# A change to a kernel

A Trainium2 kernel in raw Bass. Each change is traced through the code before it is run; then its result is given, and at the end why.

## The inputs

From the reference program:

~~~python
kernel_name = 'mk_prb_d1_jaxref_r4_e43d69'
_drawn_inputs = setup_inputs
def setup_inputs(seed: int=0):
    np.random.seed(seed)
    _w = jnp.asarray
    def _L0_attn_setup():
        import jax, jax.numpy as jnp
        import numpy as np
        import math
        D_MODEL = 256
        NUM_HEADS = 16
        D_HEAD = D_MODEL // NUM_HEADS
        N_FREQ = D_HEAD // 2 + 1
        COMPRESSION_RATIO = 0.5
        def _spectral_filter(t, mask):
            tf = jnp.fft.rfft(t, axis=-1)
            tf = tf * mask
            return jnp.fft.irfft(tf, n=t.shape[-1], axis=-1).astype(t.dtype)
        key = jax.random.key(seed)
        k_x, k_qkv, k_out, k_b, k_m = jax.random.split(key, 5)
        B, S = (2, 512)
        x = jax.random.normal(k_x, (B, S, D_MODEL), dtype=jnp.float32)
        w_qkv = jax.random.normal(k_qkv, (D_MODEL, 3 * D_MODEL), dtype=jnp.float32) / math.sqrt(D_MODEL)
        w_out = jax.random.normal(k_out, (D_MODEL, D_MODEL), dtype=jnp.float32) / math.sqrt(D_MODEL)
        b_out = jax.random.normal(k_b, (D_MODEL,), dtype=jnp.float32) * 0.01
        init_logit = math.log(COMPRESSION_RATIO / (1.0 - COMPRESSION_RATIO))
        mask_logits = init_logit + 0.1 * jax.random.normal(k_m, (N_FREQ,), dtype=jnp.float32)
        return {'x': x, 'w_qkv': w_qkv, 'w_out': w_out, 'b_out': b_out, 'mask_logits': mask_logits}
    _L0_attn_in = _L0_attn_setup()
    def _L0_ffn_setup():
        import jax, jax.numpy as jnp
        import numpy as np
        import math
        BETA = 0.9
        THRESHOLD = 1.0
        NUM_STEPS = 5
        ALPHA = 2.0
        @jax.custom_vjp
        def spike_fn(u):
            return (u > 0).astype(u.dtype)
        def _spike_fwd(u):
            return (spike_fn(u), u)
        def _spike_bwd(u, g):
            s = jnp.pi / 2.0 * ALPHA * u
            return (g * (ALPHA / 2.0) / (1.0 + s * s),)
        spike_fn.defvjp(_spike_fwd, _spike_bwd)
        key = jax.random.key(seed)
        k1, k2, k3 = jax.random.split(key, 3)
        n_embd = 256
        x = jax.random.normal(k1, (4, 512, n_embd), dtype=jnp.float32)
        W_fc = jax.random.normal(k2, (4 * n_embd, n_embd), dtype=jnp.float32) / math.sqrt(n_embd)
        W_proj = jax.random.normal(k3, (n_embd, 4 * n_embd), dtype=jnp.float32) / math.sqrt(4 * n_embd)
        return {'x': x, 'W_fc': W_fc, 'W_proj': W_proj}
    _L0_ffn_in = _L0_ffn_setup()
    _d = {'L0_attn_x': _L0_attn_in['x'], 'L0_attn_w_qkv': _L0_attn_in['w_qkv'], 'L0_attn_w_out': _L0_attn_in['w_out'], 'L0_attn_b_out': _L0_attn_in['b_out'], 'L0_attn_mask_logits': _L0_attn_in['mask_logits'], 'L0_ffn_W_fc': _L0_ffn_in['W_fc'], 'L0_ffn_W_proj': _L0_ffn_in['W_proj']}
    _x0 = _d['L0_attn_x']
    _d['L0_attn_x'] = jax.random.normal(jax.random.fold_in(jax.random.key(seed), 1), (2, 2048, 256), dtype=_x0.dtype)
    del _x0
    return _d
def setup_inputs(seed=0):
    import zlib
    import numpy as np
    out = dict(_drawn_inputs(seed))
    spreads = {}
    factors = {'L0_attn_b_out': 7.009, 'L0_attn_mask_logits': 35.705}
    for name, (base, spread) in spreads.items():
        noise = np.random.default_rng([zlib.crc32(name.encode()), seed]).standard_normal(out[name].shape)
        drawn = base * np.exp(spread * noise) if base else spread * noise
        out[name] = jnp.asarray(drawn.astype(out[name].dtype))
    for name, factor in factors.items():
        out[name] = (out[name] * factor).astype(out[name].dtype)
    return out
~~~

## The kernel

This version passes the check below. Parts that the changes do not touch are left out, as marked.

~~~python
from contextlib import ExitStack
import numpy as np
import concourse.bass as bass
from concourse import mybir
P = 128
B, S, D = 2, 2048, 256
H, DH = 16, 16
F = 4 * D
NF = DH // 2 + 1
TOK = B * S
KC = D // P
NT = TOK // P
TB = S // P
BLK = 512
NB = TOK // BLK
KT = BLK // P
QB = 2 * H * DH // P
FC = F // P
HALF = S // 2
ROWS = 4 * DH + 2
UNITS = 2 * TB
STEPS = 2 * TB
LEAD = 8
# ... lines 24 to 36 stand in the diff
EPS = 1e-5
SCALE = float(DH) ** -0.5
F32 = mybir.dt.float32
F32R = mybir.dt.float32r
# ... lines 41 to 44 left out
def build(nc, x, wqk, wv, wout, bout, logits, wfc, wproj, basis, eye, out):
    with ExitStack() as ctx:
        def sb(name, shape, dt=F32):
            return ctx.enter_context(nc.sbuf_tensor(name, shape, dt))
        def sem(name):
            return ctx.enter_context(nc.semaphore(name))
        qk_dram = nc.dram_tensor("qk_scratch", [2, H, 2, DH, TOK], F32, kind="Internal").ap()
        zero_dram = nc.dram_tensor("zero_scratch", [2, S], F32, kind="Internal").ap()
        xnT = sb("xnT", [P, KC, TOK])
# ... lines 54 to 63 stand in the diff
        wproj_sb = sb("wproj_sb", [P, FC, D])
        wout_sb = sb("wout_sb", [P, KC, D])
        bout_sb = sb("bout_sb", [P, D])
        ident = sb("ident", [P, P])
        relu_sb = sb("relu_sb", [P, FC, P])
        hid_sb = sb("hid_sb", [P, FC, P])
        y_sb = sb("y_sb", [P, D])
        lif = sb("lif", [P, 7, D])
        o_sb = sb("o_sb", [P, 2, TB // 2, 32])
        o_scaled = sb("o_scaled", [P, TB // 2, 32])
        o_turned = [sb(f"o_turned{i}", [P, D]) for i in range(2)]
        pmax = sb("pmax", [P, TB, 4])
        nmax = sb("nmax", [P, 8])
        shift = sb("shift", [P, 32])
        shiftT = sb("shiftT", [P, 32])
# ... lines 79 to 93 left out
        at = NF * P
        wqk_raw = early[:, at:at + QB * D].rearrange("p (b d) -> p b d", b=QB)
        at += QB * D
        wqk_sb = early[:, at:at + KC * QB * P].rearrange("p (c e) -> p c e", c=KC)
        at += KC * QB * P
        wv_sb = early[:, at:at + KC * D].rearrange("p (c e) -> p c e", c=KC)
        at += KC * D
        filter_sb = early[:, at:at + P]
        assert at + 2 * P <= NT * D // 2
        filter_acc = [filter_sb, early[:, at + P:at + 2 * P]]
        ends = [xnT[:, t // 4, (t % 4) * KT * D:(t % 4 + 1) * KT * D].rearrange("p (k d) -> p k d", k=KT) for t in range(NB)]
        ring = ctx.enter_context(nc.psum_tensor("ring", [P, 3, HALF], F32))
        banks = ctx.enter_context(nc.psum_tensor("banks", [P, 2, BLK], F32))
        po, misc = banks[:, 0, :], banks[:, 1, :]
        even_slot, max_slot, odd_slot = (ring[:, k, :] for k in range(3))
# ... lines 109 to 121 stand in the diff
        logits_in = sem("logits_in")
        const_in = sem("const_in")
        wfc_in = sem("wfc_in")
        wproj_in = sem("wproj_in")
        late_in = sem("late_in")
        preset = sem("preset")
# ... lines 128 to 143 left out
        lo_done = sem("lo_done")
        stored = [[sem(f"stored{i}_{k}") for k in range(2)] for i in range(QB)]
        v_ready = sem("v_ready")
        v_taken = sem("v_taken")
# ... lines 148 to 155 stand in the diff
        shift_split = sem("shift_split")
        shift_blank = sem("shift_blank")
        shift_turned = sem("shift_turned")
        shift_in = sem("shift_in")
        score_ready = sem("score_ready")
        exp_done = sem("exp_done")
        pv_done = sem("pv_done")
        vst_ready = sem("vst_ready")
# ... lines 164 to 169 stand in the diff
        lif_step = sem("lif_step")
        lif_done = sem("lif_done")
        o_blank = sem("o_blank")
        out_turned = sem("out_turned")
        out_moved = [[sem(f"out_moved{b}_{half}") for half in range(2)] for b in range(B)]
        end_x = [sem(f"end_x{i}") for i in range(NB)]
# ... lines 176 to 182 left out
        def use(i, k):
            return USES * i + 2 + k
        DOWN, UP_A, UP_B = range(USES)
# ... lines 186 to 189 left out
        def _(sp):
            for k in range(KT):
                sp.dma_start(x_in[:, 0, k, :], x_blocks[0][:, k, :]).then_inc(first_x[k], 16)
            sp.dma_start(filt[:, 0, :], logits.partition_broadcast(P)).then_inc(logits_in, 16)
            sp.dma_start(ident[:], eye).then_inc(ident_in, 16)
            sp.dma_start(basis_sb, basis).then_inc(const_in, 16)
            sp.dma_start(wqk_raw, wqk).then_inc(const_in, 16)
            sp.dma_start(wv_sb, wv.rearrange("(c p) e -> p c e", p=P)).then_inc(const_in, 16)
            sp.dma_start(x_in[:, 1], x_blocks[1]).then_inc(x_landed[1], 16)
            sp.wait_ge(preset, 1)
            for r in range(2):
                for c in range(2):
                    sp.dma_start(zero_dram[r:r + 1, c * HALF:(c + 1) * HALF],
                                 probs[0:1, 3, :]).then_inc(zero_out, 16)
            def store_block(t):
                for w in range(QB):
                    g = w % 2
                    sp.wait_ge(lo_done, QB * t + w + 1 + QK_BANKS)
# ... lines 208 to 242 stand in the diff
                row, col = h * DH % P, b * S + half * HALF
                dst = attnT[row:row + DH, h * DH // P, col:col + HALF].rearrange("e (t j q) -> e t j q", j=4, q=32)
                for j in range(4):
                    src = o_turned[half][32 * j:32 * j + DH, :].rearrange("e (t q) -> e t q", q=32)
                    sp.dma_start(dst[:, :, j, :], src).then_inc(out_moved[b][half], 16)
            def load_first(piece):
                for w in range(QB):
                    for k in range(2):
                        sp.wait_ge(stored[w][k], 32 * (piece + 1))
                cols = slice(piece * HALF, (piece + 1) * HALF)
# ... lines 253 to 302 stand in the diff
            for i in range(1, 2 * (H - 1)):
                head(i // 2, i % 2)
            head(H - 1, 0)
            head(H - 1, 1, last=True)
            move_output(B * H - 1, 1)
            for t in range(NB):
                for part in ((slice(0, KT),) if t < NB - 1 else (slice(0, KT // 2), slice(KT // 2, KT))):
                    sp.wait_ge(end_sum, t + 1 + (part.start > 0))
                    sp.dma_start(out_blocks[t][:, part, :], ends[t][:, part, :]).then_inc(end_out, 16)
            sp.wait_ge(end_out, 16 * (NB + 1))
        @block.gpsimd
        def _(pool):
# ... lines 315 to 327 stand in the diff
            pool.sem_inc(mx_taken, 2)
            pool.sem_inc(exp_done, 2)
            pool.sem_inc(pv_done, PS)
            pool.sem_inc(squared, 2)
            for free in (v_taken, lif_done):
                pool.sem_inc(free, 1)
            with pool.Fori(0, NB // 2) as n:
                for p in range(2):
                    t = 2 * n + p
                    pool.wait_ge(xb_ready, t + 1)
                    pool.tensor_copy(xnT[:, :, bass.ds(t * BLK, BLK)], xb[:, p]).then_inc(xnt_copied, 1)
            def stage_v(h, b, after):
                pool.wait_ge(pv_done, after)
                pool.tensor_copy(vst[b][:, :, 0:DH],
                                 v_all[:, b * TB:(b + 1) * TB, bass.ds(h * DH, DH)]).then_inc(vst_ready, 1)
            pool.wait_ge(v_taken, NB + 1)
# ... lines 344 to 346 left out
            def square(tile, part, k):
                c = slice(part * FC // 2, (part + 1) * FC // 2)
                pool.wait_ge(misc_taken, use(tile - 1, k) + 1)
                pool.tensor_tensor(hid_sb[:, c], relu_sb[:, c], relu_sb[:, c], ALU.mult).then_inc(squared, 1)
            square(0, 0, UP_A)
            def head(h, b, last=False):
                i = 2 * h + b
                if not last:
                    stage_v(h + b, 1 - b, STEPS * i + PS)
                square(i, 1, UP_B)
                n = LIF_LINKS * i
                pool.wait_ge(misc_taken, use(i, DOWN) + 1)
                pool.tensor_tensor(acc, zeros, zeros, ALU.add)
                pool.tensor_scalar(spks[0], y_sb[:], 1.0, None, ALU.is_gt)
                pool.tensor_scalar(decayed, y_sb[:], BETA, None, ALU.mult).then_inc(lif_step, 1)
                for step in range(1, SPIKES):
                    pool.wait_ge(lif_step, n + 1)
                    pool.tensor_tensor(upd, decayed, y_sb[:], ALU.add).then_inc(lif_step, 1)
                    pool.wait_ge(lif_step, n + 2)
                    pool.tensor_tensor(mem, upd, spks[(step + 1) % 2], ALU.subtract).then_inc(lif_step, 1)
                    pool.wait_ge(lif_step, n + 3)
                    pool.tensor_tensor(acc, acc, spks[(step + 1) % 2], ALU.add).then_inc(lif_step, 1)
                    pool.tensor_scalar(spks[step % 2], mem, 1.0, None, ALU.is_gt)
                    pool.tensor_scalar(decayed, mem, BETA, None, ALU.mult).then_inc(lif_step, 1)
                    n += 4
                pool.wait_ge(lif_step, n + 1)
                pool.tensor_tensor(acc, acc, spks[(SPIKES - 1) % 2], ALU.add).then_inc(lif_step, 1)
                pool.wait_ge(lif_step, n + 2)
                pool.tensor_tensor(carrier[:, 1:2], zeros[:, 0:1], zeros[:, 0:1], ALU.add)
                pool.tensor_copy(counts[:, bass.ds(i, 1), :].rearrange("p a d -> p (a d)"), acc).then_inc(lif_done, 1)
                if not last:
                    square(i + 1, 0, UP_A)
# ... lines 379 to 384 left out
        def _(act):
# ... lines 386 to 431 left out
            def exponentials(g, s):
                act.wait_ge(score_ready, g + 1)
                act.wait_ge(pv_done, g + 1)
                act.activation(probs[:, s % PS, :], score_slot(g), ACT.Exp, scale=SCALE).then_inc(exp_done, 1)
            def take_up(tile, part, k):
                act.wait_ge(misc_full, use(tile - 1, k) + 1)
                act.wait_ge(squared, 2 * tile + part + 1)
                act.activation(relu_sb[:, part * FC // 2:(part + 1) * FC // 2, :],
                               misc.rearrange("p (f t) -> p f t", f=FC // 2), ACT.Relu).then_inc(misc_taken, 1)
            def head(h, b, last=False):
                i = 2 * h + b
                for s in range(FIRST, STEPS + FIRST):
                    if s == 10:
                        take_up(i, 1, UP_B)
                    if s == 26:
                        act.wait_ge(misc_full, use(i, DOWN) + 1)
                        act.wait_ge(lif_done, i + 1)
                        act.activation(y_sb[:], misc[:, 0:D], ACT.Copy).then_inc(misc_taken, 1)
                    if s == 34 and not last:
                        take_up(i + 1, 0, UP_A)
                    if s < STEPS or not last:
                        exponentials(STEPS * i + s, s)
            act.wait_ge(xnt_copied, NB + 2)
            for s in range(FIRST):
                if s in (2, 3):
                    act.wait_ge(stored[s - 2][0], 32 * (NB // 2))
                if s == 4:
                    for w in (2, 3):
                        act.wait_ge(stored[w][0], 32 * (NB // 2))
# ... lines 461 to 468 left out
        def _(pe):
            def transpose_block(t, p):
                pe.wait_ge(ln_done, t + 1)
                for c in range(KC):
                    for k in range(KT):
                        mm = pe.transpose(even_slot[:, c * BLK + k * P:c * BLK + (k + 1) * P],
                                          x_norm[:, p, k, c * P:(c + 1) * P], ident[:])
                mm.then_inc(tr_done, 1)
            def fold_filter():
                pe.wait_ge(filt_dve, NF + 2)
                for w in range(QB):
                    for c in range(KC):
                        mm = pe.matmul(max_slot[:, c * BLK + w * P:c * BLK + (w + 1) * P],
                                       wqk_raw[:, w, c * P:(c + 1) * P], filter_acc[(NF - 1) % 2],
                                       start=True, stop=True)
                mm.then_inc(fold_done, 1)
            def first_max(n):
# ... lines 486 to 496 stand in the diff
                for w in range(QB):
                    pe.wait_ge(lo_done, QB * t + w + 1)
                    for c in range(KC):
                        mm = pe.matmul(qk_psum(w), wqk_sb[:, c, w * P:(w + 1) * P], xb[:, p, c, :],
                                       start=(c == 0), stop=(c == KC - 1))
                        if c == KC - 1:
                            mm.then_inc(qk_ready, 1)
                        if n is not None:
                            first_max(n + 2 * w + c)
            def project_v(t, p, n=None, tiles=range(KT)):
                pe.wait_ge(v_taken, t + 1)
                for k in tiles:
                    for c in range(KC):
                        mm = pe.matmul(odd_slot[:, k * D:(k + 1) * D], xb[:, p, c, k * P:(k + 1) * P], wv_sb[:, c, :],
                                       start=(c == 0), stop=(c == KC - 1))
                        if k == KT - 1 and c == KC - 1:
                            mm.then_inc(v_ready, 1)
# ... lines 514 to 518 left out
            pe.wait_ge(preset, 2)
            for n in range(WARM):
                pe.matmul(max_slot[:, 0:D], lif[:, 4, 0:P], lif[:, 4, :], start=True, stop=True)
# ... lines 522 to 528 left out
            pe.wait_ge(fold_taken, 1)
            for t in range(NB):
                project_qk(t, t % 2, TB * (t - 5) if t > 4 else None)
                if t < NB - 1:
# ... lines 533 to 552 stand in the diff
                pe.wait_ge(exp_done, g + 1 + 2)
                for j in range(4):
                    mm = pe.matmul(po[32 * j:32 * (j + 1), half * D:(half + 1) * D], vst[b][:, kt, :],
                                   quarters[:, j], start=(kt == 0), stop=(kt == TB - 1))
# ... lines 557 to 670 stand in the diff
            head(H - 1, 0)
            head(H - 1, 1, last=True)
            pe.wait_ge(late_in, 32)
            for t in range(NB):
                pe.wait_ge(out_moved[t * BLK // S][t * BLK % S // HALF], 64 * H)
                if t >= 3:
                    pe.wait_ge(end_sum, t - 2)
                for k in range(KT):
                    tok = t * BLK + k * P
                    for c in range(KC):
                        mm = pe.matmul(proj_end[t % 3][:, k, :], attnT[:, c, tok:tok + P], wout_sb[:, c, :],
                                       start=(c == 0), stop=(c == KC - 1))
                    if t == NB - 1 and k == KT // 2 - 1:
                        mm.then_inc(end_proj, 1)
                mm.then_inc(end_proj, 1)
        @block.vector
        def _(dve):
            LN_LINKS = 7
            def block_stats(t):
# ... lines 690 to 692 left out
                for k in range(KT):
                    if t == 0:
                        dve.wait_ge(first_x[k], 16)
                    last = dve.bn_stats(stats[:, k, :], x_in[:, p, k, :])
                last.then_inc(ln_step, 1)
                dve.wait_ge(ln_step, base + 1)
                dve.memset(carrier[:, 0:1], 0.0)
                for k in range(KT):
                    last = dve.bn_aggr(meanvar[:, k, :], stats[:, k, :])
                last.then_inc(ln_step, 1)
# ... lines 703 to 716 left out
            def block_scale(t):
# ... lines 718 to 720 left out
                for k in range(KT):
                    last = dve.tensor_scalar(x_norm[:, p, k, :], x_in[:, p, k, :], meanvar[:, k, 0:1],
                                             rstd[:, 4, k:k + 1], ALU.subtract, ALU.mult)
                last.then_inc(ln_done, 1)
# ... lines 725 to 741 left out
                        dve.scalar_tensor_tensor(out=to, in0=basis_sb[:, f, :], scalar=gate, in1=filter_acc[1 - f % 2],
                                                 op0=ALU.mult, op1=ALU.add).then_inc(filt_dve, 1)
            def first_max(n):
                tile, chunk = first_part(n)
# ... lines 746 to 755 stand in the diff
                dve.tensor_tensor(hilo[t % 2][w][:, 1, :].bitcast(F32R), qk_psum(w), hilo[t % 2][w][:, 0, :],
                                  ALU.subtract).then_inc(lo_done, 1)
            def split_shift(link, n, half, chunks=None):
                if link == 0:
                    dve.wait_ge(mx_taken, chunks + 2)
                    dve.tensor_reduce(nmax[:], pmax[:, half * 8:half * 8 + 8, :], AX, ALU.max,
# ... lines 762 to 766 left out
                    dve.wait_ge(max_step, 2 * n + 2)
                    dve.tensor_tensor(shift[:, 8:16].bitcast(F32R), nmax[:], shift[:, 0:8],
                                      ALU.subtract).then_inc(shift_split, 1)
# ... lines 770 to 776 stand in the diff
            dve.memset(o_scaled[:, :, DH:32], 0.0).then_inc(o_blank, 1)
            dve.memset(shift[:, 16:32], 0.0).then_inc(shift_blank, 1)
            normalise(0)
            build_filter()
            normalise(1)
            for t in range(NB):
                if t == NB - 1:
                    for link in range(4):
                        split_shift(link, 0, 0, 2 * TB)
                for w in range(QB):
                    if t > 4:
                        for n in range(2):
                            first_max(TB * (t - 5) + 2 * w + n)
# ... lines 790 to 799 left out
            def take_output(h, b, half):
                n = 2 * (2 * h + b) + half
                dve.wait_ge(pv_done, (n + 1) * TB + PS)
                dve.transpose(o_sb[:, half, :, :].rearrange("p t e -> p (t e)"),
                              po[:, half * D:(half + 1) * D]).then_inc(po_taken, 1)
            def normalise_output(h, b, half):
                n = 2 * (2 * h + b) + half
                dve.wait_ge(po_taken, n + 1)
                dve.reciprocal(rden[:], o_sb[:, half, :, DH]).then_inc(den_ready, 1)
# ... lines 809 to 813 left out
                if n >= 2:
                    past = n // 2 - 1
                    dve.wait_ge(out_moved[past % 2][half], 64 * (past // 2 + 1))
                else:
                    dve.wait_ge(o_blank, 1)
                dve.transpose(o_turned[half][:], o_scaled[:, :, :].rearrange("p t e -> p (t e)")).then_inc(out_turned, 1)
# ... lines 820 to 823 left out
            def end_base_of(t):
                dve.wait_ge(end_bias, t + 1)
                dve.wait_ge(lif_done, min(4 * t + 5, NT + 1))
                dve.scalar_tensor_tensor(out=ends[t], in0=counts[:, t * KT:(t + 1) * KT, :], scalar=1.0 / SPIKES,
                                         in1=ends[t], op0=ALU.mult, op1=ALU.add).then_inc(end_base, 1)
            for s in range(FIRST):
                unit_max(s, s)
            def head(h, b, last=False):
                i = 2 * h + b
                for s in range(FIRST, STEPS + FIRST):
                    g = STEPS * i + s
                    if s == TB + LAG:
                        take_output(h, b, 0)
                    if s == STEPS + LAG:
                        take_output(h, b, 1)
                    for half, start in ((1, LEAD), (0, LEAD + TB)):
                        if s == start and (half or not last):
                            for link in range(4):
                                split_shift(link, 2 * i + 2 - half, half, FIRST_MAX + g)
                    if s < LEAD or not last:
                        unit_max(g, s)
                    if s == TB + LAG + 1:
                        normalise_output(h, b, 0)
                    if last and s == TB + LAG + 1:
                        dve.wait_ge(late_in, 32)
                        for t in range(NB):
                            end_bias_of(t)
                        for t in range(2):
                            end_base_of(t)
                    if s == STEPS + LAG + 1:
                        normalise_output(h, b, 1)
# ... lines 855 to 869 left out
    one = np.zeros((NF, DH, DH))
    for f in range(NF):
        weight = 1.0 if f in (0, DH // 2) else 2.0
        one[f] = weight / DH * np.cos(2 * np.pi * f * (e[:, None] - e[None, :]) / DH)
# ... lines 874 to 877 left out
def kernel(L0_attn_x, L0_attn_w_qkv, L0_attn_w_out, L0_attn_b_out, L0_attn_mask_logits, L0_ffn_W_fc, L0_ffn_W_proj):
# ... lines 879 to 896 left out
    args = {
        name: nc.dram_tensor(name, a.shape, mybir.dt.from_np(a.dtype), kind="ExternalInput").ap()
# ... lines 899 to 904 left out
~~~

## The check

Each version is built for the chip and then run in the instruction-level simulator with its race detector on. The run must end, and the outputs must be finite and agree with the reference within bounds. A version can fail by a data race, a semaphore race, a deadlock, NaN or inf, wrong values, a read of memory that it has not written, or a refusal by the build. The simulator fills memory that was never written with NaN and refuses most reads of bytes that still belong to an earlier tile. The race detector takes semaphore waits and drains, with what follows from them, as order. Queue order serves between TensorE's matmuls and transposes, except in the row-tile case below; on another engine it does not order a compute instruction's write after an earlier compute instruction's read, whatever the distance. It also counts as data races, when nothing orders them, two engines on one PSUM bank and 32-partition quadrant, reads included; two matmuls from different row tiles of one tiling mode into one bank and quadrant; and two Pool instructions in which different Q7 cores both read or both write the same 16 partitions, the cores being counted from each operand's start partition. A wait on an engine's compute instruction covers its earlier compute instructions. Most reads of SBUF or PSUM bytes last written under another tensor's name are refused, padding included.

## Change 1, to the kernel above

~~~diff
--- before.py
+++ after.py
@@ -24,13 +24,15 @@
 FIRST_MAX = 2 * (UNITS - LEAD)
 ALONE = STEPS * (B * H - 1) + LEAD
 LAG = 2
+PRESETS = 9
 WARM = 10
 FIRST = 6
 PS = 4
 QK_BANKS = 2
 PIECE = 6 * 16
 USES = 3
-STACK = 6 * 16
+STACK = 12 * 16
+SHIFT = 8 * 16
 SIDE = 4 * DH
 SPIKES = 5
 BETA = 0.9
@@ -54,10 +56,10 @@
         v_all = sb("v_all", [P, NT, D])
         attnT = sb("attnT", [P, KC, TOK])
         counts = sb("counts", [P, NT, D], BF16)
-        qst = [sb(f"qst{i}", [ROWS, S], F32R) for i in range(2)]
-        kst = [sb(f"kst{i}", [ROWS, S], F32R) for i in range(2)]
-        qup = sb("qup", [P, S], F32R)
-        kup = [sb(f"kup{i}", [P, HALF], F32R) for i in range(2)]
+        qst = [sb(f"qst{i}", [P, S], F32R) for i in range(2)]
+        kst = [sb(f"kst{i}", [P, S], F32R) for i in range(2)]
+        shift_rows = sb("shift_rows", [P, S], F32R)
+        ones = sb("ones", [P, P], F32R)
         probs = sb("probs", [P, PS, HALF])
         vst = [sb(f"vst{i}", [P, TB, 32]) for i in range(2)]
         wfc_sb = sb("wfc_sb", [P, KC, F])
@@ -109,13 +111,16 @@
         def first_part(n):
             if n < 2 * TB:
                 return n % TB // 2, n // TB * 2 + n % 2
-            return n // 4, n % 4
+            return TB // 2 + (n - 2 * TB) // 2, n % 2
         def score_slot(g):
             if g >= ALONE:
                 return ring[:, (2 * ALONE + g - ALONE) % 3, :]
-            return ring[:, (4 * (g // 2) + g % 2) % 3, :]
+            return ring[:, (4 * (g // 2) + 1 + g % 2) % 3, :]
         def unit_slot(g):
-            return ring[:, (4 * (g // 2) + 2 + g % 2) % 3, :]
+            return ring[:, (4 * (g // 2) + 3 * (g % 2)) % 3, :]
+        def unit_of(s):
+            turn, at = divmod((s - LEAD) % UNITS, TB)
+            return turn * TB // 2 + at % (TB // 2), at // (TB // 2)
         mx = max_slot.rearrange("p (c e) -> p c e", c=2)
         proj_end = [ring[:, k, :].rearrange("p (k d) -> p k d", k=KT) for k in range(3)]
         ident_in = sem("ident_in")
@@ -148,8 +153,7 @@
         first_in = [sem(f"first_in{i}") for i in range(2)]
         stack_in = [sem(f"stack_in{i}") for i in range(2)]
         blank_in = sem("blank_in")
-        qup_in = [sem(f"qup_in{i}") for i in range(2)]
-        kup_in = [sem(f"kup_in{i}") for i in range(2)]
+        second_in = [sem(f"second_in{i}") for i in range(2)]
         mx_ready = sem("mx_ready")
         mx_taken = sem("mx_taken")
         max_step = sem("max_step")
@@ -164,6 +168,7 @@
         po_taken = sem("po_taken")
         misc_full = sem("misc_full")
         misc_taken = sem("misc_taken")
+        upper_share = sem("upper_share")
         den_ready = sem("den_ready")
         normalised = sem("normalised")
         squared = sem("squared")
@@ -208,35 +213,24 @@
                     for part in range(2):
                         dst = qk_dram[w // 2, g * 8:(g + 1) * 8, part, :, t * BLK:(t + 1) * BLK]
                         sp.dma_start(dst, hilo[t % 2][w][:, part, :]).then_inc(stored[w][t % 2], 16)
-            def load_stack(h, b):
-                tok = slice(b * S, (b + 1) * S)
-                for part in range(2):
+            def load_stack(h, b, cols, landed):
+                tok = slice(b * S + cols.start, b * S + cols.stop)
+                for side in range(2):
+                    for part in range(2):
+                        for dup in range(2):
+                            r = side * SIDE + (2 * part + dup) * DH
+                            sp.dma_start(qst[b][r:r + DH, cols].bitcast(F32), qk_dram[0, h, part, :, tok]).then_inc(landed, 16)
                     for dup in range(2):
-                        r = (2 * part + dup) * DH
-                        sp.dma_start(qst[b][r:r + DH, :].bitcast(F32), qk_dram[0, h, part, :, tok]).then_inc(stack_in[b], 16)
-                for dup in range(2):
-                    r = dup * 2 * DH
-                    src = qk_dram[1, h, :, :, tok].rearrange("r d t -> (r d) t")
-                    sp.dma_start(kst[b][r:r + 2 * DH, :].bitcast(F32), src).then_inc(stack_in[b], 16)
-            def load_upper_keys(h, b):
-                for dup in range(2):
-                    r = SIDE + dup * 2 * DH
-                    src = qk_dram[1, h, :, :, b * S:(b + 1) * S].rearrange("r d (u c e) -> (r d) u c e", u=2, c=2)
-                    sp.dma_start(kup[b][r:r + 2 * DH, :].rearrange("p (u e) -> p u e", u=2).bitcast(F32),
-                                 src[:, :, 1, :]).then_inc(kup_in[b], 16)
-            def load_upper_queries(h, b, half):
-                cols = slice(half * HALF, (half + 1) * HALF)
-                for part in range(2):
-                    for dup in range(2):
-                        r = SIDE + (2 * part + dup) * DH
-                        src = qk_dram[0, h, part, :, b * S + half * HALF:b * S + (half + 1) * HALF]
-                        sp.dma_start(qup[r:r + DH, cols].bitcast(F32), src).then_inc(qup_in[half], 16)
-            def store_shift(n, b, half):
+                        r = side * SIDE + dup * 2 * DH
+                        sp.dma_start(kst[b][r:r + 2 * DH, cols].bitcast(F32),
+                                     qk_dram[1, h, :, :, tok].rearrange("r d t -> (r d) t")).then_inc(landed, 16)
+            def store_shift(n, half):
                 sp.wait_ge(shift_turned, n + 1)
                 cols = slice(half * HALF, (half + 1) * HALF)
-                dst = qst[b][4 * DH:ROWS, cols].rearrange("r (t j q) -> r t j q", j=4, q=32)
-                for j in range(4):
-                    sp.dma_start(dst[:, :, j, :].bitcast(F32), shiftT[32 * j:32 * j + 16, :]).then_inc(shift_in, 16)
+                for side in range(2):
+                    dst = shift_rows[side * SIDE:side * SIDE + 2, cols].rearrange("r (t j q) -> r t j q", j=4, q=32)
+                    for j in range(4):
+                        sp.dma_start(dst[:, :, j, :].bitcast(F32), shiftT[32 * j:32 * j + 16, :]).then_inc(shift_in, 16)
             def move_output(i, half):
                 n, h, b = 2 * i + half, i // 2, i % 2
                 sp.wait_ge(out_turned, n + 1)
@@ -253,50 +247,50 @@
                 for part in range(2):
                     for dup in range(2):
                         r = (2 * part + dup) * DH
-                        sp.dma_start(qst[0][r:r + DH, cols].bitcast(F32), qk_dram[0, 0, part, :, cols]).then_inc(first_in[piece], 16)
+                        sp.dma_start(qst[1][r:r + DH, cols].bitcast(F32), qk_dram[0, 0, part, :, cols]).then_inc(first_in[piece], 16)
                 for dup in range(2):
                     r = dup * 2 * DH
-                    sp.dma_start(kst[0][r:r + 2 * DH, cols].bitcast(F32),
+                    sp.dma_start(kst[1][r:r + 2 * DH, cols].bitcast(F32),
                                  qk_dram[1, 0, :, :, cols].rearrange("r d t -> (r d) t")).then_inc(first_in[piece], 16)
             for t in range(NB):
                 store_block(t)
                 if t == 2:
                     sp.wait_ge(zero_out, 64)
-                    sp.dma_start(qst[0][4 * DH:ROWS, :].bitcast(F32), zero_dram).then_inc(blank_in, 16)
+                    sp.dma_start(qst[1][4 * DH:ROWS, :].bitcast(F32), zero_dram).then_inc(blank_in, 16)
                     load_first(0)
                 if t == 4:
                     load_first(1)
                 if t == 5:
+                    load_stack(0, 0, slice(0, S), stack_in[0])
                     sp.dma_start(wfc_sb[:], wfc.rearrange("(c p) e -> p c e", p=P)).then_inc(wfc_in, 16)
                     sp.dma_start(wproj_sb[:], wproj.rearrange("(c p) e -> p c e", p=P)).then_inc(wproj_in, 16)
                 if t == NB - 2:
-                    load_upper_keys(0, 0)
-                    load_upper_queries(0, 0, 1)
-                    store_shift(0, 0, 0)
+                    sp.wait_ge(preset, PRESETS)
+                    store_shift(0, 0)
+            sp.wait_ge(mx_ready, FIRST_MAX)
+            for w in range(QB):
+                sp.wait_ge(stored[w][0], 32 * 3)
+                sp.wait_ge(stored[w][1], 32 * 3)
+            load_stack(0, 1, slice(0, HALF), second_in[0])
             for w in range(QB):
                 for k in range(2):
                     sp.wait_ge(stored[w][k], 32 * (NB // 2))
+            load_stack(0, 1, slice(HALF, S), second_in[1])
             def head(h, b, last=False):
                 i = 2 * h + b
-                if not last:
-                    if i:
-                        sp.wait_ge(exp_done, STEPS * i + 2)
-                    load_stack(h + b, 1 - b)
-                    load_upper_keys(h + b, 1 - b)
-                    load_upper_queries(h + b, 1 - b, 0)
+                if i and not last:
+                    sp.wait_ge(exp_done, STEPS * i + 2)
+                    load_stack(h + b, 1 - b, slice(0, S), stack_in[1 - b])
                 if i:
                     move_output(i - 1, 1)
-                store_shift(2 * i + 1, b, 1)
-                if not last:
-                    sp.wait_ge(mx_ready, FIRST_MAX + STEPS * i + LEAD)
-                    load_upper_queries(h + b, 1 - b, 1)
-                else:
+                store_shift(2 * i + 1, 1)
+                if last:
                     sp.wait_ge(misc_full, use(i - 1, UP_B) + 1)
                     for t in range(NB):
                         sp.dma_start(ends[t], x_blocks[t]).then_inc(end_x[t], 16)
                 move_output(i, 0)
                 if not last:
-                    store_shift(2 * i + 2, 1 - b, 0)
+                    store_shift(2 * i + 2, 0)
             head(0, 0)
             sp.dma_start(wout_sb[:], wout.rearrange("(c p) e -> p c e", p=P)).then_inc(late_in, 16)
             sp.dma_start(bout_sb[:], bout.partition_broadcast(P)).then_inc(late_in, 16)
@@ -315,13 +309,17 @@
             pool.memset(probs[0:1, 3, :], 0.0).then_inc(preset, 1)
             pool.wait_ge(preset, 1)
             pool.memset(lif[:, 4, :], 0.0).then_inc(preset, 1)
+            pool.wait_ge(preset, 2)
+            pool.memset(kst[1][4 * DH:ROWS, :].bitcast(F32), 1.0).then_inc(preset, 1)
             for i in range(2):
-                pool.wait_ge(preset, 2 + 3 * i)
-                pool.memset(kst[i][4 * DH:ROWS, :].bitcast(F32), 1.0).then_inc(preset, 1)
-                pool.wait_ge(preset, 3 + 3 * i)
+                pool.wait_ge(preset, 3 + 2 * i)
                 pool.memset(vst[i][:, :, DH:DH + 1], 1.0).then_inc(preset, 1)
-                pool.wait_ge(preset, 4 + 3 * i)
+                pool.wait_ge(preset, 4 + 2 * i)
                 pool.memset(vst[i][:, :, DH + 1:32], 0.0).then_inc(preset, 1)
+            pool.wait_ge(preset, 7)
+            pool.memset(ones[:, :].bitcast(F32), 1.0).then_inc(preset, 1)
+            pool.wait_ge(preset, 8)
+            pool.memset(shift_rows[:, :].bitcast(F32), 0.0).then_inc(preset, 1)
             pool.sem_inc(tr_done, 2)
             pool.sem_inc(xnt_copied, 2)
             pool.sem_inc(lo_done, QK_BANKS)
@@ -486,11 +484,11 @@
                 (tile, chunk), c = first_part(n), n % 2
                 pe.wait_ge(mx_taken, n + 1)
                 if n == 0:
-                    pe.wait_ge(preset, 8)
+                    pe.wait_ge(preset, PRESETS)
                     pe.wait_ge(blank_in, 16)
                 if n in (0, TB):
                     pe.wait_ge(first_in[n // TB], PIECE)
-                pe.matmul(mx[:, c, :], qst[0][:, tile * P:(tile + 1) * P], kst[0][:, chunk * BLK:(chunk + 1) * BLK],
+                pe.matmul(mx[:, c, :], qst[1][0:ROWS, tile * P:(tile + 1) * P], kst[1][0:ROWS, chunk * BLK:(chunk + 1) * BLK],
                           start=True, stop=True).then_inc(mx_ready, 1)
             def project_qk(t, p, n=None):
                 pe.wait_ge(xb_ready, t + 1)
@@ -533,20 +531,27 @@
                     next_transpose(t + 1, (t + 1) % 2)
                 if t:
                     project_v(t, t % 2, TB * (t - 5) + 8 if t > 4 else None)
-            def maxima(g, unit, b):
-                tile, part = unit // 2, unit % 2
+            def rows_of(side):
+                return slice(side * SIDE, (side + 1) * SIDE)
+            def maxima(g, s, b):
+                tile, part = unit_of(s)
                 slot, toks = unit_slot(g), slice(tile * P, (tile + 1) * P)
-                pe.matmul(slot[:, 0:BLK], qst[b][0:SIDE, toks], kst[b][0:SIDE, 2 * part * BLK:(2 * part + 1) * BLK],
-                          start=True, stop=True)
-                pe.matmul(slot[:, BLK:2 * BLK], qup[SIDE:2 * SIDE, toks], kup[b][SIDE:2 * SIDE, part * BLK:(part + 1) * BLK],
-                          start=True, stop=True).then_inc(mx_ready, 1)
-            def scores(g, s, b):
+                for c in range(2):
+                    key = (2 * part + c) * BLK
+                    mm = pe.matmul(slot[:, c * BLK:(c + 1) * BLK], qst[b][rows_of(c), toks],
+                                   kst[b][rows_of(c), key:key + BLK], start=True, stop=True)
+                mm.then_inc(mx_ready, 1)
+            def scores(g, s, b, side, c):
                 half, kt = s // TB, s % TB
-                for c in range(2):
-                    q = half * HALF + c * BLK
-                    mm = pe.matmul(score_slot(g)[:, c * BLK:(c + 1) * BLK], kst[b][:, kt * P:(kt + 1) * P],
-                                   qst[b][:, q:q + BLK], start=True, stop=True)
-                mm.then_inc(score_ready, 1)
+                q = half * HALF + c * BLK
+                pe.matmul(score_slot(g)[:, c * BLK:(c + 1) * BLK], kst[b][rows_of(side), kt * P:(kt + 1) * P],
+                          qst[b][rows_of(side), q:q + BLK], start=True, stop=False)
+            def shifted(g, s, side, c):
+                q = s // TB * HALF + c * BLK
+                mm = pe.matmul(score_slot(g)[:, c * BLK:(c + 1) * BLK], ones[rows_of(side), :],
+                               shift_rows[rows_of(side), q:q + BLK], start=False, stop=True)
+                if c == 1:
+                    mm.then_inc(score_ready, 1)
             def times_v(g, s, b):
                 half, kt = s // TB, s % TB
                 quarters = probs[:, s % PS, :].rearrange("p (t j q) -> p j t q", j=4, q=32)
@@ -557,114 +562,146 @@
                 mm.then_inc(pv_done, 1)
             def taken(g):
                 return FIRST_MAX + 2 + g + 1
-            def pair(h, b, s, last=False, beside=lambda: None):
+            def score_free(x):
+                if x == 0:
+                    pe.wait_ge(mx_taken, FIRST_MAX + 2)
+                elif x == 1:
+                    pe.wait_ge(v_taken, NB + 1)
+                elif x == ALONE + 2:
+                    pe.wait_ge(mx_taken, taken(x - 3))
+                elif x > ALONE + 2:
+                    pe.wait_ge(exp_done, x)
+                elif x >= ALONE:
+                    pe.wait_ge(exp_done, x + 1)
+                elif x % 2:
+                    pe.wait_ge(mx_taken, taken(x - 2))
+                else:
+                    pe.wait_ge(exp_done, x + 2)
+            def pair(h, b, s, last=False, share=None, between=None):
                 i = 2 * h + b
                 g = STEPS * i + s
                 ahead = s < LEAD or not last
                 mb = b if s < LEAD else 1 - b
                 sb_ = b if s < STEPS else 1 - b
                 scored = s < STEPS or not last
-                if s == LEAD and ahead:
-                    pe.wait_ge(stack_in[mb], STACK * (h + 1))
-                    pe.wait_ge(kup_in[mb], 32 * (h + 1 + b))
-                    pe.wait_ge(qup_in[0], 64 * (i + 1))
-                if s == LEAD + TB and ahead:
-                    pe.wait_ge(qup_in[1], 64 * (i + 2))
+                even, odd = s % STEPS, (s + 1) % STEPS
+                if ahead:
+                    if g == 0:
+                        pe.wait_ge(stack_in[0], STACK)
+                    else:
+                        pe.wait_ge(exp_done, g + 1)
+                    if s == LEAD and i:
+                        pe.wait_ge(stack_in[mb], STACK * (h + 2 * b))
+                    if s == LEAD and i == 0:
+                        pe.wait_ge(second_in[0], STACK)
+                    if s == LEAD + TB // 2 and i == 0:
+                        pe.wait_ge(second_in[1], STACK)
+                    maxima(g, s, mb)
                 if scored:
                     if s % STEPS == 0:
-                        pe.wait_ge(shift_in, 64 * (2 * i + (3 if s else 1)))
+                        pe.wait_ge(shift_in, SHIFT * (2 * i + (3 if s else 1)))
                     if s == TB:
-                        pe.wait_ge(shift_in, 64 * (2 * i + 2))
-                    for x in (g, g + 1):
-                        if x == 1:
-                            pe.wait_ge(mx_taken, FIRST_MAX + 2)
-                        elif x >= ALONE + 3:
-                            pe.wait_ge(exp_done, x)
-                        elif x > ALONE or x % 2:
-                            pe.wait_ge(mx_taken, taken(x - 3))
-                        elif x:
-                            pe.wait_ge(exp_done, x + 2)
-                        scores(x, x % STEPS, sb_)
-                beside()
+                        pe.wait_ge(shift_in, SHIFT * (2 * i + 2))
+                    score_free(g)
+                    if share:
+                        scores(g, even, sb_, 0, 0)
+                        share(1, 0)
+                        scores(g, even, sb_, 0, 1)
+                        share(1, 1)
+                        shifted(g, even, 0, 0)
+                        score_free(g + 1)
+                        scores(g + 1, odd, sb_, 1, 0)
+                        shifted(g, even, 0, 1)
+                        scores(g + 1, odd, sb_, 1, 1)
+                        share(0, 0)
+                        shifted(g + 1, odd, 1, 0)
+                        share(0, 1)
+                        shifted(g + 1, odd, 1, 1)
+                    else:
+                        scores(g, even, sb_, 0, 0)
+                        score_free(g + 1)
+                        scores(g + 1, odd, sb_, 1, 0)
+                        for c in range(2):
+                            if c:
+                                scores(g, even, sb_, 0, 1)
+                                scores(g + 1, odd, sb_, 1, 1)
+                        for c in range(2):
+                            shifted(g, even, 0, c)
+                            shifted(g + 1, odd, 1, c)
+                if between:
+                    between()
                 if ahead:
-                    if g == 0:
-                        pe.wait_ge(v_taken, NB + 1)
-                        pe.wait_ge(kup_in[0], 32)
-                        pe.wait_ge(qup_in[1], 64)
-                    else:
-                        pe.wait_ge(mx_taken, taken(g - 1))
-                    maxima(g, (s - LEAD) % UNITS, mb)
-                if ahead:
-                    pe.wait_ge(exp_done, g + 3)
-                    maxima(g + 1, (s + 1 - LEAD) % UNITS, mb)
+                    pe.wait_ge(mx_taken, taken(g))
+                    maxima(g + 1, s + 1, mb)
                 for v in (s - LAG, s - LAG + 1):
                     if v >= 0 and (v < STEPS or not last):
                         if v % TB == 0:
                             pe.wait_ge(po_taken, 2 * i + v // TB)
                             pe.wait_ge(vst_ready, i + 1 + v // STEPS)
                         times_v(STEPS * i + v, v % STEPS, b if v < STEPS else 1 - b)
-            def up(tile, f):
+            def up(tile, f, side, c):
+                return pe.matmul(misc[:, (f % 4) * P:(f % 4 + 1) * P], wfc_sb[rows_of(side), c, f * P:(f + 1) * P],
+                                 xnT[rows_of(side), c, tile * P:(tile + 1) * P],
+                                 start=(side == 1 and c == 0), stop=(side == 0 and c == KC - 1))
+            def down(f, side):
+                return pe.matmul(misc[:, 0:D], hid_sb[rows_of(side), f, :], wproj_sb[rows_of(side), f, :],
+                                 start=(f == 0 and side == 1), stop=(f == FC - 1 and side == 0))
+            def head(h, b, last=False):
+                i = 2 * h + b
+                def share(s, side, c):
+                    opens, ends = (side, c) == (1, 0), (side, c) == (0, 1)
+                    if opens:
+                        pe.wait_ge(score_ready, STEPS * i + s)
+                    if (side, c) == (0, 0):
+                        pe.wait_ge(upper_share, TB * i + (s - FIRST) // 2 + 1)
+                    if s in (6, 8):
+                        mm = up(i, 6 + (s - 6) // 2, side, c)
+                        if ends and s == 8:
+                            mm.then_inc(misc_full, 1)
+                    if s == 10 and opens:
+                        pe.wait_ge(misc_taken, use(i, DOWN))
+                        pe.wait_ge(squared, 2 * i + 3)
+                        if i == 0:
+                            pe.wait_ge(wproj_in, 16)
+                    if s == 18 and opens:
+                        pe.wait_ge(squared, 2 * i + 4)
+                    if 10 <= s <= 24 and c == 0:
+                        mm = down((s - 10) // 2, side)
+                        if side == 0 and s == 24:
+                            mm.then_inc(misc_full, 1)
+                    if s == 26 and opens:
+                        pe.wait_ge(misc_taken, use(i, UP_A))
+                    if s == 34 and opens:
+                        pe.wait_ge(misc_taken, use(i, UP_B))
+                    if s >= 26:
+                        mm = up(i + 1, (s - 26) // 2, side, c)
+                        if ends and s == 32:
+                            mm.then_inc(misc_full, 1)
+                    if side == 1 and c == (0 if 10 <= s <= 24 else 1):
+                        mm.then_inc(upper_share, 1)
+                for s in range(FIRST, STEPS + FIRST, 2):
+                    pair(h, b, s, last, (lambda side, c: share(s, side, c)) if s <= 24 or not last else None)
+            def up_whole(tile, f):
                 for c in range(KC):
                     mm = pe.matmul(misc[:, (f % 4) * P:(f % 4 + 1) * P], wfc_sb[:, c, f * P:(f + 1) * P],
                                    xnT[:, c, tile * P:(tile + 1) * P], start=(c == 0), stop=(c == KC - 1))
                 return mm
-            def down(f):
-                return pe.matmul(misc[:, 0:D], hid_sb[:, f, :], wproj_sb[:, f, :],
-                                 start=(f == 0), stop=(f == FC - 1))
-            def head(h, b, last=False):
-                i = 2 * h + b
-                def beside(s):
-                    if s == 6:
-                        up(i, 6)
-                    if s == 8:
-                        up(i, 7).then_inc(misc_full, 1)
-                    if s == 10:
-                        pe.wait_ge(misc_taken, use(i, DOWN))
-                        pe.wait_ge(squared, 2 * i + 3)
-                        if i == 0:
-                            pe.wait_ge(wproj_in, 16)
-                        down(0)
-                    if s in (12, 14, 16):
-                        down((s - 10) // 2)
-                    if s == 18:
-                        pe.wait_ge(squared, 2 * i + 4)
-                        down(4)
-                    if s in (20, 22):
-                        down((s - 10) // 2)
-                    if s == 24:
-                        down(7).then_inc(misc_full, 1)
-                    if last:
-                        return
-                    if s == 26:
-                        pe.wait_ge(misc_taken, use(i, UP_A))
-                        up(i + 1, 0)
-                    if s in (28, 30):
-                        up(i + 1, (s - 26) // 2)
-                    if s == 32:
-                        up(i + 1, 3).then_inc(misc_full, 1)
-                    if s == 34:
-                        pe.wait_ge(misc_taken, use(i, UP_B))
-                        up(i + 1, 4)
-                    if s == 36:
-                        up(i + 1, 5)
-                for s in range(FIRST, STEPS + FIRST, 2):
-                    pair(h, b, s, last, lambda: beside(s))
             pe.wait_ge(wfc_in, 16)
             pe.wait_ge(xnt_copied, NB + 2)
             def first_up(s):
                 if s == 0:
                     pe.wait_ge(lo_done, QB * NB + QK_BANKS)
-                    up(0, 0)
-                    up(0, 1)
+                    up_whole(0, 0)
+                    up_whole(0, 1)
                 if s == 2:
-                    up(0, 2)
-                    up(0, 3).then_inc(misc_full, 1)
+                    up_whole(0, 2)
+                    up_whole(0, 3).then_inc(misc_full, 1)
                 if s == 4:
                     pe.wait_ge(misc_taken, use(-1, UP_B))
-                    up(0, 4)
-                    up(0, 5)
+                    up_whole(0, 4)
+                    up_whole(0, 5)
             for s in range(0, FIRST, 2):
-                pair(0, 0, s, beside=lambda: first_up(s))
+                pair(0, 0, s, between=lambda: first_up(s))
             for h in range(H - 1):
                 for b in range(B):
                     head(h, b)
@@ -746,10 +783,9 @@
                 dve.wait_ge(mx_ready, n + 1)
                 dve.tensor_reduce(pmax[:, tile, chunk:chunk + 1], mx[:, n % 2, :], AX, ALU.max).then_inc(mx_taken, 1)
             def unit_max(g, s):
-                unit = (s - LEAD) % UNITS
-                tile, first = unit // 2, 2 * (unit % 2)
+                tile, part = unit_of(s)
                 dve.wait_ge(mx_ready, FIRST_MAX + g + 1)
-                dve.tensor_reduce(pmax[:, tile, first:first + 2],
+                dve.tensor_reduce(pmax[:, tile, 2 * part:2 * part + 2],
                                   unit_slot(g).rearrange("p (c e) -> p c e", c=2), AX, ALU.max).then_inc(mx_taken, 1)
             def low_part(t, w):
                 dve.wait_ge(hi_ready, QB * t + w + 1)
@@ -770,7 +806,7 @@
                 if link == 3:
                     dve.wait_ge(shift_split, n + 1)
                     if n:
-                        dve.wait_ge(shift_in, 64 * n)
+                        dve.wait_ge(shift_in, SHIFT * n)
                     else:
                         dve.wait_ge(shift_blank, 1)
                     dve.transpose(shiftT[:], shift[:]).then_inc(shift_turned, 1)
~~~

### Trace

1. Hunks, in order.
 - Constants: `PRESETS = 9`, `STACK = 12 * 16`, `SHIFT = 8 * 16`.
 - Buffers: `qst`, `kst` grow to 128 rows; `qup`, `kup` go; `shift_rows`, `ones` come.
 - `first_part`, `score_slot`, `unit_slot`, `unit_of`: new maps over `ring` and `pmax`.
 - Semaphores: `second_in`, `upper_share` in; `qup_in`, `kup_in` out.
 - SP: stacks loaded on both 64-row sides; shifts go to `shift_rows`; first loads go to index 1.
 - Pool: memsets renumbered.
 - PE: first maxima read index 1; maxima, scores and the FFN are split into row halves; `pair` is reordered.
 - DVE: `unit_max` uses `unit_of`; the shift wait uses `SHIFT`.

2. Space. `qst`+`kst`+`qup`+`kup` took 16+16+8+8 = 48 KiB per partition; now it is 16+16+8+0.5 KiB. Allocation shrinks, since a tensor with fewer rows reserves the bytes on all partitions anyway.

3. Presets. probs gives 1, lif 2, `kst[1][64:66]` 3, the vst pairs 5 and 7, `ones` 8, `shift_rows` 9. The Pool waits 2, 3, 4, 5, 6, 7, 8 match. PE waits 9 at n=0; SP waits 9 before `store_shift(0, 0)`. All rows of `ones` and `shift_rows` are therefore written before reads. Rows 2..63 of each side are zero, so the K=64 product with ones yields row 0 plus row 1, the high and low shift.

4. First maxima. n=0..31 cover tiles 0..7 with chunks 0,1 then 2,3; n=32..47 cover tiles 8..15 with chunks 0,1. `unit_of(0..7)` is divmod(24+s, 16) = (1, 8+s), giving tiles 8..15, part 1. Every `pmax` entry is filled. The first shift waits `mx_taken` 34, i.e. 32 reductions: exactly tiles 0..7. n<16 needs piece 0; n=16 waits for piece 1. Rows 64:66 of index 1 come from `zero_dram` (`blank_in`) and the memset.

5. Is index 1 overwritten while first maxima read it? SP does `sp.wait_ge(mx_ready, FIRST_MAX)`, 48, before `load_stack(0, 1, ...)`. The 48th matmul covers its predecessors, and PE had waited for `first_in`, `blank_in` and the presets, so the earlier writes are ordered too. Stores for blocks 4,5 mean 3 increments of 32 per parity: `32 * 3` holds. The second half waits for four.

6. Stack counts. One call makes 2×(4+2)=12 DMAs, 192. `stack_in[0]` receives one initial load, then one in each head (h,1) but the last: PE at head (h,1), s=8 wants h+2, which is right. `stack_in[1]` receives its first load in head (1,0): PE at (h,0) wants h, right for h≥1. Head 0 uses `second_in[0]` at s=8 and `second_in[1]` at s=16; s=8..15 read tiles 0..7 and keys 0..1023, s=16 starts keys 1024. Reuse: SP waits `exp_done` STEPS*i+2, so all scores of head i-1 are finished, and with them that buffer's maxima.

7. Ring slots, pair k=g/2: both units use slot k%3, even score k+1, odd score k+2. Pair 0: units 0, scores 1 and 2. Pair 1: unit slot 1 needs exp 0: `exp_done` ≥ g+1 = 3 with two preset, correct. Score 2 in slot 2 needs exp 1: wait 4. Score 3 in slot 0 needs unit 1: `taken(1)`. The second unit of a pair waits `taken(g)`. Pair 0's slot 0 was the transposes' slot; `project_qk` waited `xb_ready` for all blocks. Slots 1 and 2 are closed by `mx_taken` FIRST_MAX+2 and `v_taken` NB+1.

8. Tail: ALONE=1000. Units 998,999 hold slot 1, scores 998,999 slots 2 and 0. Score 1000 takes slot 2 with wait 1001 (exp 998); 1001 takes slot 0 with 1002; 1002 takes slot 1 with taken(999); 1003 takes slot 2 with 1003 (exp 1000). All match.

9. Do different row tiles meet in one bank? The Trainium skill's PSUM page says two such TensorE writes collide unless software orders them. Maxima put side 0 in one bank, side 1 in the other. A score and its `shifted` use one side for each slot: even 0, odd 1. Changes of side in a ring bank pass through the exp or max waits of step 7.

10. The `misc` bank mixes sides. Side 1 to side 0: `pe.wait_ge(upper_share, TB * i + (s - FIRST) // 2 + 1)`; each head has 16 pairs, and each increments once, on c=1 for up and c=0 for down. Side 0 back to side 1: `pe.wait_ge(score_ready, STEPS * i + s)`. The last `shifted` of the preceding pair increments it after `share(0, 1)`, so that wait covers the side-0 writes. At s=6 of head 0 the predecessor is `up_whole(0, 5)`, issued after the scores and not covered; but it uses all 128 rows, not another row tile of the 64-row mode, and other columns. Queue order serves there.

11. Accumulation. An up group opens with (1,0) and closes with (0,1) within one pair; the bank-wide bit clear of the next `start` touches only finished groups. Down starts at f=0 side 1 and accumulates sixteen matmuls to f=7 side 0. Scores start and `shifted` continues in the same bank, with nothing else started there between. `misc_full` hangs on each last matmul.

12. Shifts share one buffer between batches. Half 0 is rewritten after the split at s=24, which needs units through 23; their matmuls follow scores 0..15 on PE. Half 1 is rewritten after s=8, past the previous head's scores. Waits 128×(2i+1), (2i+2), (2i+3) count stores n=2i, 2i+1, 2i+2. DVE's `SHIFT * n` before rewriting `shiftT` keeps one store in flight. `pmax` of the half being split is not written for sixteen steps, with `max_step` waited within.

13. Deadlock? Score g+1 waits for unit g-1 and exps of earlier pairs, never for score g, so delaying `shifted(g)` is safe. Pair 10 waits for ACT's take-up at s=10, which needs pair 8's `misc_full`; pair 26 waits for the copy after pair 24. DVE's output at s=18 needs pv 15, issued in pair 16. SP loads the next stack before `move_output(i - 1, 1)`, so PE's s=8 wait is fed.

14. Lines 79 to 93, with possible views over other buffers, are not printed; no verdict is drawn from them. The riskiest new access is side 0 and side 1 into `misc`, closed by `upper_share` in one direction and `score_ready` in the other. The printed lines show no fault; a pass is forecast.

Verdict before the run: it passes the check (chance of passing: 80 in 100).

### Result

The version passed the check. It also gave the right result on a Trainium2 chip.

## Why change 1 passed

A near version failed with a data race:

~~~text
PsumBankConflict: PSUM bank conflict (core 0): PE WRITE(banks) and the earlier PE WRITE(banks) both use PSUM bank 7, partitions 0-31, and nothing orders them: the earlier instruction is PE instruction #328 and engine PE is only synchronized with PE instructions through #314. PSUM collision: two Tensor Engine matmuls from different row tiles (stationary operands at SBUF partitions 64 and 0, tiling mode 64x128) write the same PSUM bank quadrant (partitions 0-127 and 0-127) without ordering. The PE array runs different row tiles of one tiling mode concurrently; on trn2 this is NRT error 1004 (PSUM_COLLISION) at 4 or more fp32 columns per matmul and silently wrong sums at 1-2 columns.
[cut]
~~~

From that version to this one:

~~~diff
--- before.py
+++ after.py
@@ -169,4 +169,5 @@
         misc_full = sem("misc_full")
         misc_taken = sem("misc_taken")
+        upper_share = sem("upper_share")
         den_ready = sem("den_ready")
         normalised = sem("normalised")
@@ -650,9 +651,11 @@
                 def share(s, side, c):
                     opens, ends = (side, c) == (1, 0), (side, c) == (0, 1)
-                    if s == 6:
-                        up(i, 6, side, c)
-                    if s == 8:
-                        mm = up(i, 7, side, c)
-                        if ends:
+                    if opens:
+                        pe.wait_ge(score_ready, STEPS * i + s)
+                    if (side, c) == (0, 0):
+                        pe.wait_ge(upper_share, TB * i + (s - FIRST) // 2 + 1)
+                    if s in (6, 8):
+                        mm = up(i, 6 + (s - 6) // 2, side, c)
+                        if ends and s == 8:
                             mm.then_inc(misc_full, 1)
                     if s == 10 and opens:
@@ -663,22 +666,18 @@
                     if s == 18 and opens:
                         pe.wait_ge(squared, 2 * i + 4)
-                    if 10 <= s < 24 and c == 0:
-                        down((s - 10) // 2, side)
-                    if s == 24 and c == 0:
-                        mm = down(7, side)
-                        if side == 0:
+                    if 10 <= s <= 24 and c == 0:
+                        mm = down((s - 10) // 2, side)
+                        if side == 0 and s == 24:
                             mm.then_inc(misc_full, 1)
                     if s == 26 and opens:
                         pe.wait_ge(misc_taken, use(i, UP_A))
-                    if s in (26, 28, 30):
-                        up(i + 1, (s - 26) // 2, side, c)
-                    if s == 32:
-                        mm = up(i + 1, 3, side, c)
-                        if ends:
-                            mm.then_inc(misc_full, 1)
                     if s == 34 and opens:
                         pe.wait_ge(misc_taken, use(i, UP_B))
-                    if s in (34, 36):
-                        up(i + 1, (s - 26) // 2, side, c)
+                    if s >= 26:
+                        mm = up(i + 1, (s - 26) // 2, side, c)
+                        if ends and s == 32:
+                            mm.then_inc(misc_full, 1)
+                    if side == 1 and c == (0 if 10 <= s <= 24 else 1):
+                        mm.then_inc(upper_share, 1)
                 for s in range(FIRST, STEPS + FIRST, 2):
                     pair(h, b, s, last, (lambda side, c: share(s, side, c)) if s <= 24 or not last else None)
~~~

The weakest place is `misc`, one PSUM bank that now takes FFN matmuls from two row tiles: `rows_of(1)` starts at partition 64, `rows_of(0)` at 0. The rule is in the PSUM page and in the message: different row tiles of one tiling mode writing the same bank and quadrant need ordering, and issue order on PE does not give it.

Two added waits give it. Before side 0, `pe.wait_ge(upper_share, TB * i + (s - FIRST) // 2 + 1)` waits for the pair's last side-1 matmul, which carries `mm.then_inc(upper_share, 1)`. Before side 1, `pe.wait_ge(score_ready, STEPS * i + s)` waits for the previous pair's last `shifted`, issued after `share(0, 1)`.

The near version lacks both waits and the increment. Its message names `banks`, bank 7, partitions 64 and 0, mode 64x128. `ring` fills six banks and `po` one more, so bank 7 is `misc`. PE was synchronized only through #314, and the earlier write is #328. The two source lines are not named; likely they are a side-1 `up` and the following side-0 `up` of one pair. Of the two added waits only the `upper_share` wait stands between those two; the `score_ready` wait comes before both and orders the preceding change of half. A version with one of the waits alone is not run.

This version also gave the right result on the chip.

The trace in hindsight. Step 10 decided it: it found that `misc` mixes sides and closed both directions with `upper_share` and `score_ready`. Its counts hold: `range(FIRST, STEPS + FIRST, 2)` is 16 pairs, equal to `TB`, with one increment per pair in every head but the last. There the pairs after `s = 24` get no `share`, so step 10's "each increments once" is too broad; it does no harm, since no later wait counts them. Step 9 gives the matching argument for the ring banks. Step 7's claim about the transposes' slot rests partly on `xb_ready` increments in left-out lines; step 14 leaves the views in lines 79 to 93 open. The pass settles both doubts for this build and these inputs.

To carry over. When a full-row matmul is split into 64-row halves that accumulate in one PSUM bank, check for a completion wait or an explicit drain at every change of half, in both directions, because PE issue order does not order different row tiles of one tiling mode in one bank and quadrant.
